# A change to a kernel

A Trainium2 kernel in Tile for eight cores. Each change is traced through the code before it is run; then its result is given, and at the end why.

## The inputs

From the reference program:

~~~python
kernel_name = 'mk_conv_seq_d1_conv_nchw64_949f32'
~~~

The reference program's inputs, by name, type and shape, before any split over the cores:

~~~text
x: bfloat16 [8, 64, 161, 400]
L0_conv_log_dt: bfloat16 [161]
L0_conv_log_A_real: bfloat16 [161, 32]
L0_conv_A_imag: bfloat16 [161, 32]
L0_conv_C_re: bfloat16 [161, 32]
L0_conv_C_im: bfloat16 [161, 32]
L0_conv_Dskip: bfloat16 [161]
L0_conv_Wout: bfloat16 [322, 161]
L0_conv_bout: bfloat16 [322]
L0_conv_w0: bfloat16 [1, 64, 161, 1]
L0_conv_b0: bfloat16 [1, 64, 161, 1]
L0_conv_w1: bfloat16 [1, 64, 161, 1]
L0_conv_b1: bfloat16 [1, 64, 161, 1]
L0_conv_Wg: bfloat16 [64, 64, 1, 1]
L0_conv_bg: bfloat16 [64]
L0_conv_Wi: bfloat16 [64, 64, 1, 1]
L0_conv_bi: bfloat16 [64]
L0_conv_Wc: bfloat16 [64, 64, 3, 1]
L0_conv_bc: bfloat16 [64]
~~~

## The kernel

This version passes the check below. Lines that stand in the diff are not repeated here, as marked.

~~~python
import math
from concourse import mybir
import concourse.bass as bass
from concourse.libnrt import PhysicalAddress, logical_to_physical_core_id, get_dma_mask_from_physical
from concourse.kernels.custom_comms.mesh import tile_mesh_allgather_device
F32 = mybir.dt.float32
BF = mybir.dt.bfloat16
I32 = mybir.dt.int32
ALU = mybir.AluOpType
ACT = mybir.ActivationFunctionType
AX = mybir.AxisListType
B, C, F, T = 8, 64, 161, 400
J = 81
TN = 50
NG = 9
GJ = 9
NEL = C * F
def input_shard_spec():
    return {"x": (None, None, None, ("core_a", "core_b", "hbm"))}
def skew(ap, offset, dims):
    return bass.AP(tensor=ap.tensor, offset=ap.offset + offset, ap=[list(d) for d in dims])
def kernel(tc, ins, outs):
    nc = tc.nc
    out = outs[0]
    x = ins["x"]
    W = {k[len("L0_conv_"):]: v for k, v in ins.items() if k != "x"}
    pid_v = nc.vector.partition_id()
    pid_s = nc.sync.partition_id()
    with tc.sbuf_pool(name="const", bufs=1) as cp, \
         tc.tile_pool(name="dram", bufs=1, space=bass.MemoryType.DRAM) as dp, \
         tc.tile_pool(name="psum", bufs=1, space=bass.MemoryType.PSUM) as pp:
        Tz = cp.tile([128, J, 128], BF, name="Tz")
        WG = cp.tile([128, J, 128], BF, name="WG")
        WA = cp.tile([128, J, 128], BF, name="WA")
        WB = cp.tile([128, J, 128], BF, name="WB")
        W2 = cp.tile([96, 2, 2, 2, J], BF, name="W2")
        WGb = cp.tile([128, 128], BF, name="WGb")
        WIb = cp.tile([128, 128], BF, name="WIb")
        BA = cp.tile([128, 128], BF, name="BA")
        BB = cp.tile([128, 128], BF, name="BB")
        C1 = cp.tile([41, NG, 128], BF, name="C1")
        C2 = cp.tile([41, NG, 128], BF, name="C2")
        R1 = [cp.tile([41, GJ, TN], BF, name=f"R1_{i}") for i in range(2)]
        R2 = [cp.tile([41, GJ, TN], BF, name=f"R2_{i}") for i in range(2)]
# ... lines 45 to 61 stand in the diff
        kp = dp.tile([2 * J, 128], BF, name="kp")
        with tc.sbuf_pool(name="setup", bufs=1) as sp:
            def t_(shape, name, dt=F32):
                return sp.tile(shape, dt, name=name)
            prm = t_([J, 4, 2, 32], "prm", BF)
            dd = t_([J, 2, 2], "dd", BF)
            nc.vector.memset(prm[:], 0.0)
            nc.vector.memset(dd[:], 0.0)
            for i, k in enumerate(("log_A_real", "A_imag", "C_re", "C_im")):
                eng = nc.sync if i % 2 == 0 else nc.scalar
                eng.dma_start(out=prm[0:80, i], in_=W[k][0:160].rearrange("(j h) n -> j h n", h=2))
                eng.dma_start(out=prm[80:81, i, 0], in_=W[k][160:161])
            for i, k in enumerate(("log_dt", "Dskip")):
                nc.scalar.dma_start(out=dd[0:80, i], in_=W[k][0:160].rearrange("(j h) -> j h", h=2))
                nc.scalar.dma_start(out=dd[80:81, i, 0:1], in_=W[k][160:161][None, :])
            load_x(0)
            wr = t_([J, 2, 2, F], "wr", BF)
            nc.gpsimd.memset(wr[:], 0.0)
            for zz in range(2):
                nc.scalar.dma_start(out=wr[0:80, zz], in_=W["Wout"][161 * zz:161 * zz + 160].rearrange("(j h) f -> j h f", h=2))
                nc.scalar.dma_start(out=wr[80:81, zz, 0], in_=W["Wout"][161 * zz + 160:161 * zz + 161])
            braw = t_([1, 322], "braw", BF)
            nc.scalar.dma_start(out=braw[:], in_=W["bout"][:][None, :])
            rawG = t_([128, 128], "rawG", BF)
            rawI = t_([128, 128], "rawI", BF)
            rawC = t_([128, 64, 3], "rawC", BF)
            wn = {k: t_([128, F], "n" + k, BF) for k in ("w0", "b0", "w1", "b1")}
            nc.gpsimd.memset(rawG[:], 0.0)
            nc.gpsimd.memset(rawI[:], 0.0)
            bir = t_([128, 1], "bir", BF)
            bgr = t_([1, 2, 128], "bgr", BF)
            for h in range(2):
                sl = slice(64 * h, 64 * h + 64)
                nc.sync.dma_start(out=rawG[sl, sl], in_=W["Wg"][:, :, 0, 0])
                nc.sync.dma_start(out=rawI[sl, sl], in_=W["Wi"][:, :, 0, 0])
                nc.sync.dma_start(out=rawC[sl], in_=W["Wc"][:, :, :, 0])
                for k in wn:
                    nc.sync.dma_start(out=wn[k][sl], in_=W[k][0, :, :, 0])
                nc.sync.dma_start(out=bir[sl], in_=W["bi"][:][:, None])
                nc.sync.dma_start(out=bgr[:, 0, sl], in_=W["bg"][:][None, :])
                nc.sync.dma_start(out=bgr[:, 1, sl], in_=W["bc"][:][None, :])
            ei = t_([J, 8], "ei", I32)
            nc.gpsimd.iota(ei[:], [[-1, 8]], base=7, channel_multiplier=0)
            ex = t_([J, 9], "ex")
            nc.vector.tensor_copy(out=ex[:, 0:8], in_=ei[:])
            e8 = t_([J, 8], "e8")
            nc.vector.tensor_scalar(out=e8[:], in0=ex[:, 0:8], scalar1=8.0, scalar2=None, op0=ALU.mult)
            nc.vector.tensor_copy(out=ex[:, 8:9], in_=e8[:, bass.ds(pid_v, 1)])
            m0 = t_([J, 1], "m0")
            nc.vector.tensor_scalar(out=m0[:], in0=ex[:, 8:9], scalar1=0.0, scalar2=None, op0=ALU.is_equal)
            HN = 64
            dt_ = t_([J, 2], "dt_")
            nc.scalar.activation(out=dt_[:], in_=dd[:, 0], func=ACT.Exp)
            ar = t_([J, 2, 32], "ar")
            nc.scalar.activation(out=ar[:], in_=prm[:, 0], func=ACT.Exp)
            nc.vector.tensor_scalar(out=ar[:], in0=ar[:], scalar1=-1.0, scalar2=None, op0=ALU.mult)
            ai = t_([J, 2, 32], "ai")
            nc.vector.tensor_copy(out=ai[:], in_=prm[:, 1])
            dr = t_([J, 2, 32], "dr")
            u = t_([J, 2, 32], "u")
            for h in range(2):
                nc.vector.tensor_scalar(out=dr[:, h], in0=ar[:, h], scalar1=dt_[:, h:h + 1], scalar2=None, op0=ALU.mult)
                nc.vector.tensor_scalar(out=u[:, h], in0=ai[:, h], scalar1=dt_[:, h:h + 1], scalar2=1.0 / (2 * math.pi), op0=ALU.mult, op1=ALU.mult)
            def fl(t):
                return t[:].rearrange("p h n -> p (h n)")
            exb = ex[:, None, :].to_broadcast([J, HN, 9])
            mag = t_([J, HN, 9], "mag")
            ang = t_([J, HN, 9], "ang")
            nc.vector.tensor_tensor(out=mag[:], in0=fl(dr)[:, :, None].to_broadcast([J, HN, 9]), in1=exb, op=ALU.mult)
            nc.scalar.activation(out=mag[:], in_=mag[:], func=ACT.Exp)
            nc.vector.tensor_tensor(out=ang[:], in0=fl(u)[:, :, None].to_broadcast([J, HN, 9]), in1=exb, op=ALU.mult)
            MG = 12582912.0
            kk = t_([J, HN, 9], "kk")
            Pr = t_([J, HN, 9], "Pr")
            Pi = t_([J, HN, 9], "Pi")
            TW = 6.283185
            nc.vector.tensor_scalar(out=kk[:], in0=ang[:], scalar1=MG, scalar2=-MG, op0=ALU.add, op1=ALU.add)
            nc.vector.tensor_tensor(out=kk[:], in0=ang[:], in1=kk[:], op=ALU.subtract)
            nc.scalar.activation(out=Pi[:], in_=kk[:], func=ACT.Sin, scale=TW)
            k2 = t_([J, HN, 9], "k2")
            nc.vector.tensor_scalar(out=ang[:], in0=kk[:], scalar1=0.25, scalar2=None, op0=ALU.add)
            nc.vector.tensor_scalar(out=k2[:], in0=ang[:], scalar1=MG, scalar2=-MG, op0=ALU.add, op1=ALU.add)
            nc.vector.tensor_tensor(out=k2[:], in0=ang[:], in1=k2[:], op=ALU.subtract)
            nc.scalar.activation(out=Pr[:], in_=k2[:], func=ACT.Sin, scale=TW)
            nc.vector.tensor_tensor(out=Pi[:], in0=Pi[:], in1=mag[:], op=ALU.mult)
            nc.vector.tensor_tensor(out=Pr[:], in0=Pr[:], in1=mag[:], op=ALU.mult)
            def mul(o, a, b):
                nc.vector.tensor_tensor(out=o, in0=a, in1=b, op=ALU.mult)
            def add(o, a, b, op=ALU.add):
                nc.vector.tensor_tensor(out=o, in0=a, in1=b, op=op)
            sm = {k: t_([J, HN], "s_" + k) for k in ("a", "b", "c", "wr", "wi", "z1", "qr", "qi")}
            arf, aif = fl(ar), fl(ai)
            cr = prm[:, 2].rearrange("p h n -> p (h n)")
            ci = prm[:, 3].rearrange("p h n -> p (h n)")
            S = {k: v[:] for k, v in sm.items()}
            zi = Pi[:, :, 6]
            nc.vector.tensor_scalar(out=S["z1"], in0=Pr[:, :, 6], scalar1=-1.0, scalar2=None, op0=ALU.add)
            mul(S["a"], arf, arf)
            mul(S["b"], aif, aif)
            add(S["a"], S["a"], S["b"])
            nc.vector.reciprocal(out=S["c"], in_=S["a"])
            nc.vector.tensor_scalar(out=S["c"], in0=S["c"], scalar1=2.0, scalar2=None, op0=ALU.mult)
            mul(S["a"], S["z1"], arf)
            mul(S["b"], zi, aif)
            add(S["a"], S["a"], S["b"])
            mul(S["wr"], S["a"], S["c"])
            mul(S["a"], zi, arf)
            mul(S["b"], S["z1"], aif)
            add(S["a"], S["a"], S["b"], ALU.subtract)
            mul(S["wi"], S["a"], S["c"])
            def cmul(orr, oi, a_r, a_i, b_r, b_i):
                mul(S["a"], a_r, b_r)
                mul(S["b"], a_i, b_i)
                mul(S["c"], a_r, b_i)
                mul(S["z1"], a_i, b_r)
                add(orr, S["a"], S["b"], ALU.subtract)
                add(oi, S["c"], S["z1"])
            cmul(S["qr"], S["qi"], cr, ci, S["wr"], S["wi"])
            cmul(S["wr"], S["wi"], S["qr"], S["qi"], Pr[:, :, 8], Pi[:, :, 8])
            p1 = t_([J, HN, 8], "p1")
            p2 = t_([J, HN, 8], "p2")
            mul(p1[:], Pr[:, :, 0:8], S["wr"][:, :, None].to_broadcast([J, HN, 8]))
            mul(p2[:], Pi[:, :, 0:8], S["wi"][:, :, None].to_broadcast([J, HN, 8]))
            add(p1[:], p1[:], p2[:], ALU.subtract)
            kl = t_([J, 2, 8], "kl")
            nc.vector.tensor_reduce(out=kl[:], in_=p1[:].rearrange("p (h n) l -> p h l n", h=2), axis=AX.X, op=ALU.add)
            for h in range(2):
                nc.vector.scalar_tensor_tensor(out=kl[:, h, 7:8], in0=dd[:, 1, h:h + 1], scalar=m0[:, 0:1], in1=kl[:, h, 7:8], op0=ALU.mult, op1=ALU.add)
            kmine = t_([128, 16], "kmine", BF)
            kall = t_([128, 8, 16], "kall", BF)
            nc.vector.memset(kmine[:], 0.0)
            nc.vector.tensor_copy(out=kmine[0:J, :], in_=kl[:].rearrange("p h l -> p (h l)"))
            tile_mesh_allgather_device(tc, kall[:], kmine[:], "R p f -> S p R f", replica_groups=[list(range(8))])
            kseq = t_([J, 2, 128], "kseq", BF)
            nc.vector.memset(kseq[:], 0.0)
            for h in range(2):
                nc.vector.tensor_copy(out=kseq[:, h, 0:64].rearrange("p (r l) -> p r l", l=8), in_=kall[0:J, :, 8 * h:8 * h + 8])
            nc.sync.dma_start(out=kp[:].rearrange("(j h) l -> j h l", h=2), in_=kseq[:])
            nc.vector.memset(Tz[:], 0.0)
            for h in range(2):
                src = kp[:]
                nc.sync.dma_start(out=Tz[64 * h:64 * h + 64, :, 64 * h:64 * h + 64],
                                  in_=skew(src, h * 128, [[1, 64], [256, J], [1, 64]]))
            nc.gpsimd.memset(ident[:], 1.0)
            nc.gpsimd.affine_select(out=ident[:], in_=ident[:], pattern=[[1, 128]], compare_op=ALU.is_equal, fill=0.0, base=0, channel_multiplier=-1)
            for h in range(2):
                nc.gpsimd.memset(flip[:, h], 1.0)
                nc.gpsimd.affine_select(out=flip[:, h], in_=flip[:, h], pattern=[[1, 64]], compare_op=ALU.is_equal, fill=0.0, base=-63 - 64 * h, channel_multiplier=1)
# ... lines 210 to 218 stand in the diff
                nc.gpsimd.affine_select(out=t[:], in_=t[:], pattern=[[1, GJ], [0, TN]], compare_op=ALU.is_equal, fill=0.0, base=32, channel_multiplier=-1)
            nc.gpsimd.affine_select(out=dA[:], in_=dA[:], pattern=[[1, GJ], [0, TN]], compare_op=ALU.is_equal, fill=0.0, base=0, channel_multiplier=-1)
            for t in Ys:
                nc.gpsimd.memset(t[:, :, 81:96], 0.0)
                nc.gpsimd.memset(t[64:128, :, 80:81], 1.0)
            for t in Hs:
                nc.gpsimd.memset(t[64:128, 80, :], 0.0)
            nc.gpsimd.memset(C1[:], 0.0)
            nc.gpsimd.memset(C2[:], 0.0)
            for h in range(2):
                nj = 81 - h
                ps = pp.tile([J, 2, 2, 82], BF, name="ps", tag="tr", bufs=2)
                for hp in range(2):
                    for zz in range(2):
                        nc.tensor.transpose(ps[0:nj, hp, zz, 0:81], wr[:, zz, hp, h:161:2], ident[0:J, 0:J])
                nc.scalar.mul(out=W2[0:nj, h, :, 0, :], in_=ps[0:nj, :, 0, 0:81], mul=0.5)
                nc.scalar.copy(out=W2[0:nj, h, :, 1, :], in_=ps[0:nj, :, 1, 0:81])
            bo2 = t_([1, 2, 2, J], "bo2", BF)
            nc.vector.memset(bo2[:], 0.0)
            for hp in range(2):
                for zz in range(2):
                    nc.vector.tensor_scalar(out=bo2[:, hp, zz, 0:81 - hp], in0=braw[:, 161 * zz + hp:161 * zz + 161:2], scalar1=0.5 if zz == 0 else 1.0, scalar2=None, op0=ALU.mult)
            nc.sync.dma_start(out=W2[80:81, 1].rearrange("p a b c -> p (a b c)"), in_=bo2[:].rearrange("p a b c -> p (a b c)"))
            def base(dst, raw):
                ps = pp.tile([128, 128], BF, name="ps", tag="tr", bufs=2)
                nc.tensor.transpose(ps[:], raw[:], ident[:])
                nc.scalar.copy(out=dst[:], in_=ps[:])
            base(WGb, rawG)
            base(WIb, rawI)
            ra = t_([128, 2, 64], "ra", BF)
            rb_ = t_([128, 2, 64], "rb_", BF)
            nc.gpsimd.memset(ra[:], 0.0)
            nc.gpsimd.memset(rb_[:], 0.0)
            for dst, g, h, k in ((ra, 0, 0, 0), (ra, 0, 1, 1), (ra, 1, 1, 0), (rb_, 0, 0, 2), (rb_, 1, 0, 1), (rb_, 1, 1, 2)):
                sl = slice(64 * g, 64 * g + 64)
                nc.gpsimd.tensor_copy(out=dst[sl, h, :], in_=rawC[sl, :, k])
# ... lines 255 to 261 stand in the diff
                nc.gpsimd.tensor_copy(out=s[0:64, 1:82], in_=wn[k][0:64, 0:161:2])
# ... lines 263 to 280 stand in the diff
                        a1 = slice(9 * k, 9 * k + 9)
                        if not conv:
                            nc.tensor.matmul(ps[0:9, i], lhsT=wj["w0"][:, a], rhs=WGb[:], start=True, stop=True)
                            nc.tensor.matmul(ps[32:41, i], lhsT=wj["b0"][:, a], rhs=WGb[:], start=True, stop=False)
                            nc.tensor.matmul(ps[32:41, i], lhsT=on9[:], rhs=bgr[:, 0], start=False, stop=True)
                        else:
                            nc.tensor.matmul(ps[0:9, i], lhsT=wj["w1"][:, a1], rhs=BA[:], start=True, stop=False)
                            nc.tensor.matmul(ps[0:9, i], lhsT=wj["w1"][:, a], rhs=BB[:], start=False, stop=True)
                            nc.tensor.matmul(ps[32:41, i], lhsT=wj["b1"][:, a1], rhs=BA[:], start=True, stop=False)
                            nc.tensor.matmul(ps[32:41, i], lhsT=wj["b1"][:, a], rhs=BB[:], start=False, stop=False)
# ... lines 291 to 322 stand in the diff
                nc.vector.tensor_scalar(out=y[:].bitcast(I32), in0=v[:].bitcast(I32), scalar1=-0.5, scalar2=float(0x5f3759df), op0=ALU.mult, op1=ALU.add)
                for _ in range(2):
                    nc.vector.tensor_tensor(out=a[:], in0=y[:], in1=y[:], op=ALU.mult)
                    stt(out=a[:], in0=a[:], scalar=-0.5, in1=v[:], op0=ALU.mult, op1=ALU.mult)
                    stt(out=y[:], in0=a[:], scalar=1.5, in1=y[:], op0=ALU.add, op1=ALU.mult)
                nc.vector.tensor_tensor(out=a[:], in0=y[:], in1=v[:], op=ALU.mult)
                nc.vector.tensor_scalar(out=a[:], in0=a[:], scalar1=1e-8, scalar2=None, op0=ALU.add)
                with nc.allow_low_precision(reason="rstd feeds bf16 operands"):
                    nc.vector.reciprocal(out=rb[:], in_=a[:])
# ... lines 332 to 338 stand in the diff
                    if rank == 0:
# ... lines 340 to 441 stand in the diff
~~~

## The check

Each version is built for the chip and then run in the instruction-level simulator with its race detector on. The run must end, and the outputs must be finite and agree with the reference within bounds. A version can fail by a data race, a semaphore race, a deadlock, NaN or inf, wrong values, a read of memory that it has not written, or a refusal by the build. The simulator fills memory that was never written with NaN and refuses most reads of bytes that still belong to an earlier tile. Tile gives a tile its slot at its first write; tiles of one tag take their slots in the order in which the code first writes them, while other ready work may be reordered; a deadlock over slots is found when the kernel is built.

## Change 1, to the kernel above

~~~diff
--- before.py
+++ after.py
@@ -45,17 +45,18 @@
         dA = cp.tile([41, GJ, TN], BF, name="dA")
         ident = cp.tile([128, 128], BF, name="ident")
         flip = cp.tile([128, 2, 64], BF, name="flip")
-        ones = cp.tile([128, 32], BF, name="ones")
+        ones = cp.tile([128, 64], BF, name="ones")
         Es = cp.tile([128, 128], F32, name="Es")
         Eq = cp.tile([128, 128], F32, name="Eq")
         bi2 = cp.tile([128, 1], F32, name="bi2")
-        Xs = [cp.tile([128, J, TN], BF, name=f"X{i}") for i in range(2)]
+        Xs = [cp.tile([128, J, TN], BF, name=f"X{i}") for i in range(3)]
         Ys = [cp.tile([128, TN, 96], BF, name=f"Y{i}") for i in range(2)]
-        Hs = [cp.tile([128, J, TN], BF, name=f"H{i}") for i in range(2)]
+        Hs = [cp.tile([128, J, TN], BF, name=f"H{i}") for i in range(1)]
+        wf = {k: cp.tile([128, J], F32, name="f" + k) for k in ("w0", "w1")}
         def load_x(b):
-            X = Xs[b % 2]
-            nc.scalar.dma_start(out=X[0:64, :, :], in_=x[b, :, 0:161:2, :])
-            nc.scalar.dma_start(out=X[64:128, 0:80, :], in_=x[b, :, 1:161:2, :])
+            X = Xs[b % 3]
+            nc.sync.dma_start(out=X[0:64, :, :], in_=x[b, :, 0:161:2, :])
+            nc.sync.dma_start(out=X[64:128, 0:80, :], in_=x[b, :, 1:161:2, :])
         for t in Xs:
             nc.gpsimd.memset(t[64:128, 80, :], 0.0)
         nc.gpsimd.memset(W2[:], 0.0)
@@ -210,9 +211,8 @@
             nc.gpsimd.memset(ones[:], 1.0)
             nc.gpsimd.memset(Es[:], 0.0)
             nc.gpsimd.memset(Eq[:], 0.0)
-            for q in (0, 32):
-                nc.gpsimd.memset(Es[q:q + 1, :], 1.0 / NEL)
-                nc.gpsimd.memset(Eq[q + 64:q + 65, :], 1.0 / (NEL - 1))
+            nc.gpsimd.memset(Es[0:1, :], 1.0 / NEL)
+            nc.gpsimd.memset(Eq[64:65, :], 1.0 / (NEL - 1))
             nc.gpsimd.memset(dA[:], 1.0)
             for t in R1 + R2:
                 nc.gpsimd.memset(t[:], 1.0)
@@ -255,7 +255,6 @@
             base(BA, ra[:].rearrange("p h c -> p (h c)"))
             base(BB, rb_[:].rearrange("p h c -> p (h c)"))
             wj = {}
-            wf = {}
             for k in wn:
                 s = t_([128, J + 1], "j" + k, BF)
                 nc.gpsimd.memset(s[:], 0.0)
@@ -263,18 +262,14 @@
                 nc.gpsimd.tensor_copy(out=s[64:128, 1:81], in_=wn[k][64:128, 1:161:2])
                 wj[k] = s
                 if k[0] == "w":
-                    f = t_([128, J], "f" + k)
-                    nc.gpsimd.tensor_copy(out=f[:], in_=s[:, 1:82])
-                    wf[k] = f
+                    nc.gpsimd.tensor_copy(out=wf[k][:], in_=s[:, 1:82])
             nc.gpsimd.tensor_copy(out=bi2[:], in_=bir[:])
             on9 = t_([1, GJ], "on9", BF)
             nc.gpsimd.memset(on9[:], 1.0)
-            for j in range(J):
-                nc.vector.tensor_scalar(out=WG[:, j], in0=WGb[:], scalar1=wf["w0"][:, j:j + 1], scalar2=None, op0=ALU.mult)
             for g0 in range(0, NG, 4):
                 n = min(4, NG - g0)
                 for Cx, conv in ((C1, 0), (C2, 1)):
-                    ps = pp.tile([41, 4, 128], F32, name="ps", tag="mm", bufs=3)
+                    ps = pp.tile([41, 4, 128], F32, name="ps", tag="mm", bufs=2)
                     for i in range(n):
                         k = g0 + i
                         a = slice(9 * k + 1, 9 * k + 10)
@@ -291,32 +286,26 @@
                             nc.tensor.matmul(ps[32:41, i], lhsT=on9[:], rhs=bgr[:, 1], start=False, stop=True)
                     nc.scalar.copy(out=Cx[0:9, g0:g0 + n], in_=ps[0:9, 0:n])
                     nc.scalar.copy(out=Cx[32:41, g0:g0 + n], in_=ps[32:41, 0:n])
-            for j in range(J):
-                nc.gpsimd.tensor_scalar(out=WB[:, j], in0=BB[:], scalar1=wf["w1"][:, j:j + 1], scalar2=None, op0=ALU.mult)
-                nc.scalar.activation(out=WA[:, j], in_=BA[:], func=ACT.Copy, scale=wf["w1"][:, j:j + 1])
         buf = [dp.tile([C, F, T], BF, name=f"buf{b}") for b in range(B)]
         with tc.sbuf_pool(name="work", bufs=2) as wp, \
              tc.collective(replica_groups=[list(range(8))], shared_outs=[t[:] for t in buf], sems=B) as cc:
-            def stats(src, sqs, R, par):
-                st = pp.tile([128, GJ, TN], F32, name="st", tag="st", bufs=1)
-                for base_, get in ((0, lambda k: src[:, 9 * k:9 * k + 9, :]), (64, sqs)):
-                    for k in range(NG):
-                        q = base_ + 32 * (k % 2)
-                        nc.tensor.matmul(st[q:q + 32], lhsT=ones[:], rhs=get(k), start=(k < 2), stop=(k >= NG - 2))
+            stt = nc.vector.scalar_tensor_tensor
+            RNG = [(0, 12), (12, 24), (24, 36), (36, 50)]
+            St = [dict() for _ in range(B)]
+            def ln_chain(st, R):
                 sr = wp.tile([128, TN], F32, name="sr", tag="sr")
-                nc.vector.tensor_reduce(out=sr[:], in_=st[:].rearrange("p j t -> p t j"), axis=AX.X, op=ALU.add)
-                s2 = pp.tile([128, 2, TN], F32, name="s2", tag="st", bufs=1)
-                nc.tensor.matmul(s2[:, 0], lhsT=Es[:], rhs=sr[:], start=True, stop=True)
-                nc.tensor.matmul(s2[:, 1], lhsT=Eq[:], rhs=sr[:], start=True, stop=True)
+                nc.vector.tensor_reduce(out=sr[:], in_=st[:, 0:GJ * TN].rearrange("p (j t) -> p t j", j=GJ), axis=AX.X, op=ALU.add)
+                s2 = st[:, 0:2 * TN]
+                nc.tensor.matmul(s2[:, 0:TN], lhsT=Es[:], rhs=sr[:], start=True, stop=True)
+                nc.tensor.matmul(s2[:, TN:2 * TN], lhsT=Eq[:], rhs=sr[:], start=True, stop=True)
                 mq = wp.tile([128, 2, TN], F32, name="mq", tag="mq")
-                nc.vector.tensor_copy(out=mq[:], in_=s2[:])
+                nc.vector.tensor_copy(out=mq[:].rearrange("p a t -> p (a t)"), in_=s2)
                 m, q = mq[:, 0], mq[:, 1]
                 v = wp.tile([128, TN], F32, name="v", tag="v")
                 y = wp.tile([128, TN], F32, name="y", tag="y")
                 a = wp.tile([128, TN], F32, name="a", tag="a")
                 rb = wp.tile([128, TN], BF, name="rb", tag="rb")
                 nm = wp.tile([128, TN], BF, name="nm", tag="nm")
-                stt = nc.vector.scalar_tensor_tensor
                 stt(out=a[:], in0=m, scalar=-float(NEL) / (NEL - 1), in1=m, op0=ALU.mult, op1=ALU.mult)
                 nc.vector.tensor_tensor(out=v[:], in0=a[:], in1=q, op=ALU.add)
                 nc.vector.tensor_scalar(out=v[:], in0=v[:], scalar1=1e-30, scalar2=None, op0=ALU.max)
@@ -332,7 +321,7 @@
                 stt(out=nm[0:9], in0=m[0:9], scalar=-1.0, in1=rb[0:9], op0=ALU.mult, op1=ALU.mult)
                 nc.vector.tensor_tensor(out=R[0:9], in0=dA[0:9], in1=nm[0:9, None, :].to_broadcast([9, GJ, TN]), op=ALU.mult)
                 return rb
-            def send(b, O):
+            def send(b, pieces):
                 for arm in tc.SwitchCoreId([mybir.EngineType.Pool], n=128):
                     rank = arm.logical % 8
                     dst = PhysicalAddress.from_phys(logical_to_physical_core_id(arm.logical - rank))
@@ -340,102 +329,220 @@
                         tot = 0
                         for q in range(1, 8):
                             tot += bin(get_dma_mask_from_physical(logical_to_physical_core_id(arm.logical + q), dst.phys)).count("1")
-                        if b == 0:
+                        if not St[0].get("entered"):
                             cc.wait_entry_barrier(synchronizes=[t[:] for t in buf])
-                        cc.wait_inc(cc.sems[b], 2 * tot, acquire=[buf[b][:]])
+                        cc.wait_inc(cc.sems[b], len(pieces) * tot, acquire=[buf[b][:]])
                         continue
                     mask = get_dma_mask_from_physical(arm.pa.phys, dst.phys)
                     t0 = rank * TN
-                    cc.remote_dma(buf[b][:, 0:161:2, t0:t0 + TN], O[64:128, :, :], remote_sem=cc.sems[b],
-                                  pid=dst.pnc, routing_id=dst.rid, dma_engine_mask=mask)
-                    cc.remote_dma(buf[b][:, 1:161:2, t0:t0 + TN], O[0:64, 1:81, :], remote_sem=cc.sems[b],
-                                  pid=dst.pnc, routing_id=dst.rid, dma_engine_mask=mask)
+                    for mk, src in pieces:
+                        cc.remote_dma(mk(t0), src, remote_sem=cc.sems[b],
+                                      pid=dst.pnc, routing_id=dst.rid, dma_engine_mask=mask)
+                St[0]["entered"] = True
             def finish(b):
                 nc.sync.dma_start(out=out[b].rearrange("c f t -> c (f t)"), in_=buf[b][:].rearrange("c f t -> c (f t)"),
                                   cond=pid_s < 1)
-            for b in range(B):
-                X, Y, H = Xs[b % 2], Ys[b % 2], Hs[b % 2]
-                if b > 0:
-                    load_x(b)
+            def A1(b, k):
+                X, Y = Xs[b % 3], Ys[b % 2]
+                ps = pp.tile([128, GJ, TN], F32, name="ps", tag="tr", bufs=2)
+                for i in range(GJ):
+                    j = 9 * k + i
+                    nc.tensor.matmul(ps[:, i], lhsT=Tz[:, j], rhs=X[:, j], start=True, stop=True)
+                yv = Y[:, :, :].rearrange("p t j -> p j t")
+                if k < NG - 1:
+                    nc.scalar.activation(out=yv[:, 9 * k:9 * k + 9], in_=ps[:], func=ACT.Gelu)
+                else:
+                    nc.scalar.activation(out=yv[:, 72:80], in_=ps[:, 0:8], func=ACT.Gelu)
+                    nc.scalar.activation(out=yv[0:64, 80:81], in_=ps[0:64, 8:9], func=ACT.Gelu)
+            def A2T(b, c):
+                S, Y = St[b], Ys[b % 2]
+                t0 = 6 * c
+                nt = min(6, TN - t0)
+                pt = pp.tile([96, 6, 128], BF, name="pt", tag="tr", bufs=2)
+                for i in range(nt):
+                    nc.tensor.transpose(pt[:, i], Y[:, t0 + i, :], flip[:].rearrange("p h c -> p (h c)"))
+                Yt = wp.tile([96, 6, 128], BF, name="Yt", tag="Yt", bufs=3)
+                nc.vector.tensor_copy(out=Yt[:, 0:nt], in_=pt[:, 0:nt])
+                S["Yt", c] = Yt
+            def A2Z(b, c, s0):
+                S = St[b]
+                t0 = 6 * c
+                nt = min(6, TN - t0)
+                if s0 >= nt:
+                    return
+                if "X1" not in S:
+                    S["X1"] = wp.tile([128, J, TN], BF, name="X1", tag="X1")
+                x1v = S["X1"][:].rearrange("p j t -> p t j")
+                Yt = S["Yt", c]
+                ns = min(3, nt - s0)
+                zp = pp.tile([128, 3, 2, J], F32, name="zp", tag="wo", bufs=2)
+                for i in range(ns):
+                    for h in range(2):
+                        for hp in range(2):
+                            nc.tensor.matmul(zp[64 * hp:64 * hp + 64, i], lhsT=Yt[:, s0 + i, 64 * h:64 * h + 64],
+                                             rhs=W2[:, h, hp], start=(h == 0), stop=(h == 1))
+                th = wp.tile([128, 3, J], BF, name="th", tag="th", bufs=3)
+                nc.scalar.activation(out=th[:, 0:ns], in_=zp[:, 0:ns, 1, :], func=ACT.Tanh, scale=0.5)
+                stt(out=x1v[:, t0 + s0:t0 + s0 + ns], in0=th[:, 0:ns], scalar=1.0, in1=zp[:, 0:ns, 0, :], op0=ALU.add, op1=ALU.mult)
+            def A2S(b, c):
+                S, X = St[b], Xs[b % 3]
+                X1 = S["X1"]
+                t0 = 6 * c
+                t1 = min(t0 + 6, TN)
+                r = min(t0 // 12, 3)
+                if t0 == RNG[r][0]:
+                    S["sq", r] = wp.tile([128, J, 14], BF, name="sq1", tag="sq1", bufs=2)
+                sq = S["sq", r]
+                o = t0 - RNG[r][0]
+                nc.gpsimd.tensor_tensor(out=X1[:, :, t0:t1], in0=X1[:, :, t0:t1], in1=X[:, :, t0:t1], op=ALU.add)
+                nc.scalar.activation(out=sq[:, :, o:o + t1 - t0], in_=X1[:, :, t0:t1], func=ACT.Square)
+            def ST1(b, r):
+                S = St[b]
+                if r == 0:
+                    S["st1"] = pp.tile([128, 512], F32, name="st1", tag="st1", bufs=1)
+                st = S["st1"]
+                t0, t1 = RNG[r]
+                v = st[:, 0:GJ * TN].rearrange("p (j t) -> p j t", j=GJ)
                 for k in range(NG):
-                    ps = pp.tile([128, GJ, TN], F32, name="ps", tag="tr", bufs=2)
-                    for i in range(GJ):
-                        j = 9 * k + i
-                        nc.tensor.matmul(ps[:, i], lhsT=Tz[:, j], rhs=X[:, j], start=True, stop=True)
-                    yv = Y[:, :, :].rearrange("p t j -> p j t")
-                    if k < NG - 1:
-                        nc.scalar.activation(out=yv[:, 9 * k:9 * k + 9], in_=ps[:], func=ACT.Gelu)
-                    else:
-                        nc.scalar.activation(out=yv[:, 72:80], in_=ps[:, 0:8], func=ACT.Gelu)
-                        nc.scalar.activation(out=yv[0:64, 80:81], in_=ps[0:64, 8:9], func=ACT.Gelu)
-                X1 = wp.tile([128, J, TN], BF, name="X1", tag="X1")
-                x1v = X1[:].rearrange("p j t -> p t j")
-                sq1 = wp.tile([128, J, TN], BF, name="sq1", tag="sq1", bufs=1)
-                for c0 in range(0, TN, 12):
-                    c1 = min(c0 + 12, TN)
-                    for t0 in range(c0, c1, 6):
-                        nt = min(6, c1 - t0)
-                        pt = pp.tile([96, 6, 128], BF, name="pt", tag="tr", bufs=2)
-                        for i in range(nt):
-                            nc.tensor.transpose(pt[:, i], Y[:, t0 + i, :], flip[:].rearrange("p h c -> p (h c)"))
-                        Yt = wp.tile([96, 6, 128], BF, name="Yt", tag="Yt", bufs=3)
-                        nc.vector.tensor_copy(out=Yt[:, 0:nt], in_=pt[:, 0:nt])
-                        for s0 in range(0, nt, 3):
-                            ns = min(3, nt - s0)
-                            zp = pp.tile([128, 3, 2, J], F32, name="zp", tag="wo", bufs=2)
-                            for i in range(ns):
-                                for h in range(2):
-                                    for hp in range(2):
-                                        nc.tensor.matmul(zp[64 * hp:64 * hp + 64, i], lhsT=Yt[:, s0 + i, 64 * h:64 * h + 64],
-                                                         rhs=W2[:, h, hp], start=(h == 0), stop=(h == 1))
-                            th = wp.tile([128, 3, J], BF, name="th", tag="th", bufs=3)
-                            nc.scalar.activation(out=th[:, 0:ns], in_=zp[:, 0:ns, 1, :], func=ACT.Tanh, scale=0.5)
-                            nc.vector.scalar_tensor_tensor(out=x1v[:, t0 + s0:t0 + s0 + ns], in0=th[:, 0:ns], scalar=1.0,
-                                                           in1=zp[:, 0:ns, 0, :], op0=ALU.add, op1=ALU.mult)
-                    nc.gpsimd.tensor_tensor(out=X1[:, :, c0:c1], in0=X1[:, :, c0:c1], in1=X[:, :, c0:c1], op=ALU.add)
-                    nc.scalar.activation(out=sq1[:, :, c0:c1], in_=X1[:, :, c0:c1], func=ACT.Square)
-                r1 = stats(X1, lambda k: sq1[:, 9 * k:9 * k + 9, :], R1[b % 2], b)
-                for k in range(NG):
-                    if k % 3 == 0:
-                        Xn = wp.tile([128, 27, TN], BF, name="Xn", tag="Xn", bufs=2)
-                        nc.vector.tensor_tensor(out=Xn[:], in0=X1[:, 9 * k:9 * k + 27], in1=r1[:, None, :].to_broadcast([128, 27, TN]), op=ALU.mult)
-                    pg = pp.tile([128, GJ, TN], F32, name="pg", tag="mm", bufs=3)
-                    nc.tensor.matmul(pg[:], lhsT=C1[:, k], rhs=R1[b % 2][:], start=True, stop=False, skip_group_check=True)
-                    for i in range(GJ):
-                        nc.tensor.matmul(pg[:, i], lhsT=WG[:, 9 * k + i], rhs=Xn[:, 9 * (k % 3) + i], start=False, stop=(i == GJ - 1), skip_group_check=True)
-                    tg = wp.tile([128, GJ, TN], BF, name="tg", tag="tg")
-                    nc.scalar.activation(out=tg[:], in_=pg[:], func=ACT.Tanh, scale=0.5)
-                    px = pp.tile([128, GJ, TN], F32, name="px", tag="mm", bufs=3)
-                    nc.tensor.matmul(px[:], lhsT=WIb[:], rhs=X1[:, 9 * k:9 * k + 9], start=True, stop=True)
-                    nc.vector.tensor_scalar(out=tg[:], in0=tg[:], scalar1=0.5, scalar2=0.5, op0=ALU.mult, op1=ALU.add)
-                    if k < NG - 1:
-                        nc.vector.scalar_tensor_tensor(out=H[:, 9 * k:9 * k + 9], in0=px[:], scalar=bi2[:, 0:1], in1=tg[:], op0=ALU.add, op1=ALU.mult)
-                    else:
-                        nc.vector.scalar_tensor_tensor(out=H[:, 72:80], in0=px[:, 0:8], scalar=bi2[:, 0:1], in1=tg[:, 0:8], op0=ALU.add, op1=ALU.mult)
-                        nc.vector.scalar_tensor_tensor(out=H[0:64, 80:81], in0=px[0:64, 8:9], scalar=bi2[0:64, 0:1], in1=tg[0:64, 8:9], op0=ALU.add, op1=ALU.mult)
-                sqs = []
-                for k in range(NG):
-                    sl = slice(9 * k, 9 * k + 9)
-                    sq = wp.tile([128, 9, TN], BF, name="sq", tag="sq", bufs=6)
-                    nc.gpsimd.tensor_tensor(out=sq[:], in0=H[:, sl], in1=H[:, sl], op=ALU.mult)
-                    sqs.append(sq)
-                r2 = stats(H, lambda k: sqs[k][:], R2[b % 2], b)
-                for k in range(3):
-                    sl = slice(27 * k, 27 * k + 27)
-                    nc.vector.tensor_tensor(out=H[:, sl], in0=H[:, sl], in1=r2[:, None, :].to_broadcast([128, 27, TN]), op=ALU.mult)
-                O = wp.tile([128, J, TN], BF, name="O", tag="O")
-                for k in range(NG):
-                    pc = pp.tile([128, GJ, TN], F32, name="pc", tag="mm", bufs=3)
-                    nc.tensor.matmul(pc[:], lhsT=C2[:, k], rhs=R2[b % 2][:], start=True, stop=False, skip_group_check=True)
-                    for i in range(GJ):
-                        q = 9 * k + i
-                        if q > 0:
-                            nc.tensor.matmul(pc[:, i], lhsT=WA[:, q - 1], rhs=H[:, q - 1], start=False, stop=False, skip_group_check=True)
-                        nc.tensor.matmul(pc[:, i], lhsT=WB[:, q], rhs=H[:, q], start=False, stop=(i == GJ - 1), skip_group_check=True)
-                    nc.scalar.copy(out=O[:, 9 * k:9 * k + 9], in_=pc[:])
-                nc.sync.dma_start(out=buf[b][:, 0:161:2, 0:TN], in_=O[64:128, :, :], cond=pid_s < 1)
-                nc.sync.dma_start(out=buf[b][:, 1:161:2, 0:TN], in_=O[0:64, 1:81, :], cond=pid_s < 1)
-                send(b, O)
-                if b > 0:
-                    finish(b - 1)
-            finish(B - 1)
+                    nc.tensor.matmul(v[0:64, :, t0:t1], lhsT=ones[:], rhs=S["X1"][:, 9 * k:9 * k + 9, t0:t1], start=(k == 0), stop=(k == NG - 1))
+                    nc.tensor.matmul(v[64:128, :, t0:t1], lhsT=ones[:], rhs=S["sq", r][:, 9 * k:9 * k + 9, 0:t1 - t0], start=(k == 0), stop=(k == NG - 1))
+            def L1(b):
+                S = St[b]
+                S["r1"] = ln_chain(S["st1"], R1[b % 2])
+            def XN(b, k):
+                S = St[b]
+                Xn = wp.tile([128, 9, TN], BF, name="Xn", tag="Xn", bufs=4)
+                nc.vector.tensor_tensor(out=Xn[:], in0=S["X1"][:, 9 * k:9 * k + 9], in1=S["r1"][:, None, :].to_broadcast([128, 9, TN]), op=ALU.mult)
+                S["Xn", k] = Xn
+            def G(b, k):
+                S, H = St[b], Hs[0]
+                Xn = S["Xn", k]
+                pg = pp.tile([128, GJ, TN], F32, name="pg", tag="mm", bufs=2)
+                nc.tensor.matmul(pg[:], lhsT=C1[:, k], rhs=R1[b % 2][:], start=True, stop=False, skip_group_check=True)
+                for i in range(GJ):
+                    nc.tensor.matmul(pg[:, i], lhsT=WG[:, 9 * k + i], rhs=Xn[:, i], start=False, stop=(i == GJ - 1), skip_group_check=True)
+                tg = wp.tile([128, GJ, TN], BF, name="tg", tag="tg", bufs=3)
+                nc.scalar.activation(out=tg[:], in_=pg[:], func=ACT.Tanh, scale=0.5)
+                px = pp.tile([128, GJ, TN], F32, name="px", tag="mm", bufs=2)
+                nc.tensor.matmul(px[:], lhsT=WIb[:], rhs=S["X1"][:, 9 * k:9 * k + 9], start=True, stop=True)
+                nc.vector.tensor_scalar(out=tg[:], in0=tg[:], scalar1=0.5, scalar2=0.5, op0=ALU.mult, op1=ALU.add)
+                if k < NG - 1:
+                    stt(out=H[:, 9 * k:9 * k + 9], in0=px[:], scalar=bi2[:, 0:1], in1=tg[:], op0=ALU.add, op1=ALU.mult)
+                else:
+                    stt(out=H[:, 72:80], in0=px[:, 0:8], scalar=bi2[:, 0:1], in1=tg[:, 0:8], op0=ALU.add, op1=ALU.mult)
+                    stt(out=H[0:64, 80:81], in0=px[0:64, 8:9], scalar=bi2[0:64, 0:1], in1=tg[0:64, 8:9], op0=ALU.add, op1=ALU.mult)
+                sq = wp.tile([128, GJ, TN], BF, name="sq2", tag="sq2", bufs=4)
+                eng = nc.gpsimd if k % 3 else nc.scalar
+                if k % 3:
+                    nc.gpsimd.tensor_tensor(out=sq[:], in0=H[:, 9 * k:9 * k + 9], in1=H[:, 9 * k:9 * k + 9], op=ALU.mult)
+                else:
+                    nc.scalar.activation(out=sq[:], in_=H[:, 9 * k:9 * k + 9], func=ACT.Square)
+                S["sq2", k] = sq
+            def ST2(b, k):
+                S, H = St[b], Hs[0]
+                if k == 0:
+                    S["st2"] = pp.tile([128, 512], F32, name="st2", tag="st2", bufs=1)
+                st = S["st2"]
+                nc.tensor.matmul(st[0:64, 0:450], lhsT=ones[:], rhs=H[:, 9 * k:9 * k + 9], start=(k == 0), stop=(k == NG - 1))
+                nc.tensor.matmul(st[64:128, 0:450], lhsT=ones[:], rhs=S["sq2", k][:], start=(k == 0), stop=(k == NG - 1))
+            def L2(b):
+                S = St[b]
+                S["r2"] = ln_chain(S["st2"], R2[b % 2])
+            def HN(b, k):
+                S, H = St[b], Hs[0]
+                sl = slice(9 * k, 9 * k + 9)
+                eng = nc.vector if k < 3 else nc.gpsimd
+                eng.tensor_tensor(out=H[:, sl], in0=H[:, sl], in1=S["r2"][:, None, :].to_broadcast([128, 9, TN]), op=ALU.mult)
+            def CV(b, k):
+                S, H = St[b], Hs[0]
+                if k % 3 == 0:
+                    S["O", k // 3] = wp.tile([128, 27, TN], BF, name="O", tag="O", bufs=4)
+                O = S["O", k // 3]
+                pc = pp.tile([128, GJ, TN], F32, name="pc", tag="mm", bufs=2)
+                nc.tensor.matmul(pc[:], lhsT=C2[:, k], rhs=R2[b % 2][:], start=True, stop=False, skip_group_check=True)
+                for i in range(GJ):
+                    q = 9 * k + i
+                    if q > 0:
+                        nc.tensor.matmul(pc[:, i], lhsT=WA[:, q - 1], rhs=H[:, q - 1], start=False, stop=False, skip_group_check=True)
+                    nc.tensor.matmul(pc[:, i], lhsT=WB[:, q], rhs=H[:, q], start=False, stop=(i == GJ - 1), skip_group_check=True)
+                nc.scalar.copy(out=O[:, 9 * (k % 3):9 * (k % 3) + 9], in_=pc[:])
+            def OUT(b, third):
+                O = St[b]["O", third]
+                q0, q1 = 27 * third, 27 * third + 27
+                lo = 1 if third == 0 else 0
+                dst1 = lambda t0: buf[b][:, 2 * q0:2 * q1 - 1:2, t0:t0 + TN]
+                dst0 = lambda t0: buf[b][:, 2 * (q0 + lo) - 1:2 * q1 - 2:2, t0:t0 + TN]
+                nc.sync.dma_start(out=dst1(0), in_=O[64:128], cond=pid_s < 1)
+                nc.sync.dma_start(out=dst0(0), in_=O[0:64, lo:27], cond=pid_s < 1)
+                St[b].setdefault("p", []).append((dst1, O[64:128, :, :], dst0, O[0:64, lo:27, :]))
+                send(b, [(dst1, O[64:128]), (dst0, O[0:64, lo:27])])
+            deferred = []
+            for j in range(J):
+                deferred.append(lambda j=j: nc.vector.tensor_scalar(out=WG[:, j], in0=WGb[:], scalar1=wf["w0"][:, j:j + 1], scalar2=None, op0=ALU.mult))
+            for j in range(J):
+                deferred.append(lambda j=j: nc.gpsimd.tensor_scalar(out=WB[:, j], in0=BB[:], scalar1=wf["w1"][:, j:j + 1], scalar2=None, op0=ALU.mult))
+                deferred.append(lambda j=j: nc.vector.tensor_scalar(out=WA[:, j], in0=BA[:], scalar1=wf["w1"][:, j:j + 1], scalar2=None, op0=ALU.mult))
+            ok = lambda b: 0 <= b < B
+            GATE = {2: (0, 1), 3: (2, 3), 4: (4, 5), 5: (6, 7, 8)}
+            CONV = {7: (0, 1), 8: (2, 3)}
+            CONVN = {0: (4, 5, 6), 1: (7, 8)}
+            load_x(1)
+            with tc.manual_schedule(engines={mybir.EngineType.PE}):
+                for it in range(-2, B + 1):
+                    a1, a2, b, c = it + 2, it + 1, it, it - 1
+                    for k in range(9):
+                        work = []
+                        if ok(b):
+                            work += [("G", b, g) for g in GATE.get(k, ())]
+                            work += [("C", b, g) for g in CONV.get(k, ())]
+                        if ok(c):
+                            work += [("C", c, g) for g in CONVN.get(k, ())]
+                        def do(n):
+                            while work and n:
+                                typ, bb, g = work.pop(0)
+                                (G if typ == "G" else CV)(bb, g)
+                                n -= 1
+                        if ok(b):
+                            for g in GATE.get(k, ()):
+                                XN(b, g)
+                        if k < 8:
+                            if ok(a2):
+                                A2T(a2, k + 1)
+                        elif ok(a1):
+                            A2T(a1, 0)
+                        do(1)
+                        if ok(a2):
+                            A2Z(a2, k, 0)
+                        do(1)
+                        if ok(a2):
+                            A2Z(a2, k, 3)
+                            A2S(a2, k)
+                            if k in (2, 4, 6):
+                                ST1(a2, k // 2 - 1)
+                        if ok(b):
+                            if k == 0:
+                                ST1(b, 3)
+                                L1(b)
+                            for g in GATE.get(k - 1, ()):
+                                ST2(b, g)
+                            if k == 6:
+                                L2(b)
+                                for g in range(NG):
+                                    HN(b, g)
+                        do(9)
+                        if ok(a1):
+                            for g in ((0, 1) if k == 0 else (k + 1,) if k < 8 else ()):
+                                A1(a1, g)
+                        if ok(c):
+                            if k == 1:
+                                OUT(c, 0)
+                                OUT(c, 1)
+                            if k == 2:
+                                OUT(c, 2)
+                            if k == 6:
+                                finish(c)
+                        if k == 4 and 2 <= it + 3 < B:
+                            load_x(it + 3)
+                        for _ in range({-1: 14, 0: 14}.get(it, 0)):
+                            if deferred:
+                                deferred.pop(0)()
~~~

### Trace

1. Hunks in order.
 - Constants: `ones` becomes 64 columns wide, `Xs` three tiles, `Hs` one; `wf` moves to the `const` pool; `load_x` moves to the sync queue.
 - `Es`/`Eq`: one live row each, 0 and 64.
 - Setup: `mm` goes to two buffers; the WG, WB and WA products leave setup.
 - `stats` becomes `ln_chain`, which reuses the `st` bank for `s2`.
 - `send` takes `pieces`; the wait becomes `len(pieces) * tot`; the barrier is keyed on `St[0]`.
 - The loop body becomes stages over `it` from -2 to 8, with PE in manual order. Tags: `tr`, `mm`, `wo`, `st1`, `st2` in PSUM; `X1`, `Yt`, `th`, `sq1`, `Xn`, `tg`, `sq2`, `O` in SBUF.

2. Space. PSUM: tr 2 + mm 2 + wo 2 + st1 1 + st2 1 = 8 banks. The largest tiles are 2048 bytes (`st1`, `st2` and setup's `ps` on `mm`), then 1944 (`zp`) and 1800 (`pg`), so each fits its bank. SBUF per partition: four matrices 82,944, Xs 24,300, Ys 19,200, H 8,100, the rest about 13,700, so const is about 148,300. Work: X1 16,200, O 10,800, Yt 4,608, sq1 4,536, Xn 3,600, sq2 3,600, tg 2,700, th 1,458, chain 2,800, so about 50,300. The total of about 198,600 is over 13 KiB below the 208 KiB the Trainium skill's SBUF page gives as usable.

3. Statistics values. `v[0:64, :, t0:t1]` takes `ones` with 64 columns, so every row of the half holds the full partition sum. Nine k accumulate with `start=(k == 0)`. For r=1 that start clears bits over the whole bank in quadrants 0 and 1. Does it destroy r=0? The skill's PSUM page says only bits are cleared, not data, and r=0 has already had its k=8. Its columns are never written again in that tile until `s2`. The halves lie in different quadrants, so their interleaving is independent. Ranges 12+12+12+14 cover 50. `Es` row 0 and `Eq` row 64 then read one row each, replacing the two half sums of the old form.

4. `s2 = st[:, 0:2 * TN]` overwrites what the reduce into `sr` reads. The matmul takes `sr` as operand, so it follows the reduce. The second `start=True` clears bits, but the first product is complete data. The copy to `mq` reads 100 columns, all written.

5. Deferred weights: 81 WG, then 81 WB/WA pairs, 243 entries; 14 per k over `it`=-1 and 0 is 252 pops. At `it`=-1, 126 are popped, so WG is complete before `G(0, 0)` at `it`=0, k=2. `CV(0, 0)` is traced at `it`=0, k=7, after 126+98=224 pops: 71 full pairs. `CV(0,0)` and `CV(0,1)` need q up to 17, and k=8 needs up to 35. The rest is out before `it`=1. Every weight has its writer traced first, and `wf` outlives `setup`.

6. Data buffers. X: `load_x(it + 3)` at k=4 refills slot `it % 3`, whose batch `it` was last read by A2S at `it`-1. Batches 0 and 1 are loaded explicitly, 2 at `it`=-1. The zero row 80 is set in all three. H: `CV(c)` ends at k=1 and `G(b, 0)` writes at k=2. X1: `a2` and `b` are live, two slots. R1 and R2 alternate by batch.

7. Slots under fixed PE order. sq2 (4): at k=5, G6 and G7 join 4 and 5, then ST2 4 and 5 run before G8, so the peak is four. sq1 (2): at k=4 range 2 takes range 0's slot, freed by ST1 at k=2; at the next k=0 the new range 0 takes range 2's slot, freed at k=6, beside range 3. Yt peaks at two of three. st1 is finished by `L1` at k=0 before the new tile at k=2. st2 ends at k=6. Xn peaks at three of four. O: the fourth tile is the next batch's third 0; its third 1 needs the old third 0, sent at the earlier k=1. No slot waits on a later PE instruction.

8. Output slices. Third 0: `dst1` is 0:53:2, 27 rows; `dst0` is 1:52:2, 26 rows against `O[0:64, 1:27]`. Third 1: 54:107:2 and 53:106:2, 27 each. Third 2: 108:161:2 and 107:160:2, 27 each. All match, and CV 3..5 and 6..8 precede their OUT.

9. Semaphores. Before, each batch had one `send`: 2 DMAs per sender, one wait of `2 * tot` on `cc.sems[b]`, met only when everything had arrived. Now `send` runs three times per batch, always with `remote_sem=cc.sems[b]`, and rank 0 waits three times with `cc.wait_inc(cc.sems[b], len(pieces) * tot, acquire=[buf[b][:]])`, `len(pieces)`=2. Let each sender's mask give e increments per DMA, so tot = 7e and each wait is for 14e out of 42e in all.

10. Which increments can satisfy the first wait? Intended: third 0 from all seven senders. At k=1, however, `OUT(c, 0)` and `OUT(c, 1)` are issued back to back, and nothing on a sender waits for rank 0's first wait. Core 1 may have delivered both thirds (4e), as may cores 2 and 3 (12e), while core 4 supplies 2e: 14e is reached with nothing from cores 5, 6 and 7. Even on one core, the skill's DMA page says two DMAs are not ordered in completion and that two in flight on one semaphore can fill each other's count. It asks for one semaphore per slot in flight.

11. Does another line order this? The entry barrier runs once, before the first wait, and does not separate thirds. `sems=B` supplies eight semaphores, one per batch. The local DMAs on sync do not touch the remote semaphore. The second wait has the same defect against `OUT(c, 2)`. If waits are cumulative, the third (42e) is determinate, so the values `finish` reads would be right; the first two acquires remain ambiguous, which is the form of race the detector checks.

12. Barrier flag: `St[0]["entered"] = True` stands after the arm loop, so all rank 0 arms of the first send get the barrier. In `send`, non-zero ranks never wait on rank 0's data, so Pool's wait on rank 0 blocks no sender; no cycle appears.

13. Weighing: arithmetic, space, slots and weight order close. The fault met first is the per-batch semaphore shared by three sends with intermediate waits, which different increments can meet. It follows from the program's order, not from a particular schedule. The internals of `wait_inc` are not printed, which leaves some chance of a pass. The forecast is a semaphore race on `cc.sems[b]`, at batch 0's first or second wait.

Verdict before the run: it fails with a semaphore race (chance of passing: 23 in 100).

### Result

The version failed with a semaphore race.

~~~text
concourse.bass_interp.WorkerRaceCondition: Worker process crashed during simulation: 1 (exit code 1)
Worker 1 raised bass_rust.SemaphoreRace: SP (I-31726) waits for semaphore $102 collective_1_88 >= 160, which can be met by core 1 (I-2562) (incremented it to 16), core 1 (I-2563) (incremented it to 32), core 1 (I-2820) (incremented it to 48), core 1 (I-2821) (incremented it to 64), core 3 (I-2566) (incremented it to 80), core 3 (I-2567) (incremented it to 96), core 3 (I-2824) (incremented it to 112), core 2 (I-2564) (incremented it to 128), core 3 (I-2825) (incremented it to 144), core 2 (I-2565) (incremented it to 160) and also by core 2 (I-2822) (incremented it to 224), core 2 (I-2823) (incr [cut]
~~~

## Trying a fix

Steps 9 to 11 found this. The count 160 is 2 * tot, so tot is 80; SP's next access to buf[b] carries the wait. Cores 1 and 3 meet it with four increments each, core 2 with two; I-2822 is an alternative. The message is cut.

~~~diff
--- before.py
+++ after.py
@@ -322,5 +322,5 @@
                 nc.vector.tensor_tensor(out=R[0:9], in0=dA[0:9], in1=nm[0:9, None, :].to_broadcast([9, GJ, TN]), op=ALU.mult)
                 return rb
-            def send(b, pieces):
+            def send(b, pieces, last):
                 for arm in tc.SwitchCoreId([mybir.EngineType.Pool], n=128):
                     rank = arm.logical % 8
@@ -332,5 +332,6 @@
                         if not St[0].get("entered"):
                             cc.wait_entry_barrier(synchronizes=[t[:] for t in buf])
-                        cc.wait_inc(cc.sems[b], len(pieces) * tot, acquire=[buf[b][:]])
+                        if last:
+                            cc.wait_inc(cc.sems[b], 3 * len(pieces) * tot, acquire=[buf[b][:]])
                         continue
                     mask = get_dma_mask_from_physical(arm.pa.phys, dst.phys)
@@ -476,5 +477,5 @@
                 nc.sync.dma_start(out=dst0(0), in_=O[0:64, lo:27], cond=pid_s < 1)
                 St[b].setdefault("p", []).append((dst1, O[64:128, :, :], dst0, O[0:64, lo:27, :]))
-                send(b, [(dst1, O[64:128]), (dst0, O[0:64, lo:27])])
+                send(b, [(dst1, O[64:128]), (dst0, O[0:64, lo:27])], third == 2)
             deferred = []
             for j in range(J):
~~~

The count is announced once per batch, after the last third's local writes: 3 * 2 * 80 = 480, which is every increment the batch's semaphore receives. No other increment can stand in, and finish still waits for all data. Thirds still leave separately and no tile is added. The remaining risks are a first send whose rank 0 arm holds only the entry barrier, and a value or memory fault hidden by the early stop. Chance of passing: 77 in 100.

The patched version passed the check.

The run confirms that with one announced count per batch the check passes; nothing was run on a chip. The patch cures the fault: 3 * len(pieces) * tot is the batch's full count, and `finish` alone needs it. It gives up the two intermediate acquires, which no printed read of a third uses; thirds still leave in separate sends. The factor 3 must match the number of `OUT` calls. No other `cc.wait_inc` is printed.

## Why change 1 failed

The rule, from the message and the settled behaviour of `cc.wait_inc`: a wait for a count that different sets of unordered remote increments can meet is a race, even if every later reader waits for the full total. Before the change, each batch had one send and one announced count, `2 * tot`, which was everything its semaphore received, so no later increment could stand in.

On a chip only the checker objects: rank 0's local DMAs write columns 0 to 50, peers write from `rank * TN`, and `finish` follows all three announced counts (not run).

The trace in hindsight. The forecast was right, and steps 9 to 11 decided it.

Step 9, "rank 0 waits three times", and step 12, "Pool's wait on rank 0", are false: `cc.wait_inc` executes nothing and holds no engine by default; later accesses of `buf[b]` wait. So step 11's "The local DMAs on sync do not touch the remote semaphore" is false too: on rank 0 those of the next `OUT` wait for its count.

Step 9's "14e out of 42e" assumes equal masks; 160 / 14 is not whole, so the senders' counts differ.

Step 13's "batch 0's" is a guess; the message names no batch. Its doubt about `wait_inc` is settled: intermediate counts do become waits. Step 11's remark that `finish` would read right values holds. The second threshold's defect, named there, is absent from the patched version, whose pass bears out the arithmetic, space and slot steps as far as the check tests them.

To carry over. When one send per batch is split into several on the same semaphore, check whether each intermediate `cc.wait_inc` threshold can be filled by increments of a later send that are ordered neither after the wait nor after all the increments that it counts.
